# A change to a kernel

A Trainium2 kernel in raw Bass. Each change is traced through the code before it is run; then its result is given, and at the end why.

## The kernel

This version passes the check below. Parts that the changes do not touch are left out, as marked.

~~~python
from contextlib import ExitStack
import concourse.bass as bass
from concourse import mybir
F32 = mybir.dt.float32
BF16 = mybir.dt.bfloat16
I32 = mybir.dt.int32
ALU = mybir.AluOpType
ACT = mybir.ActivationFunctionType
AX = mybir.AxisListType
ENG = mybir.EngineType
P = 128
D = 128
# ... lines 13 to 16 left out
BLOCKS = -(-NODES // P)
# ... lines 18 to 20 left out
FULL_TILES = EDGES // P
TAIL_EDGES = EDGES - FULL_TILES * P
CHUNKS = -(-(EDGE_TILES + BLOCKS - 1) // P)
STEPS = CHUNKS * P
BATCH = 16
GROUP = 4
GPB = BATCH // GROUP
NBATCH = STEPS // BATCH
PAD_DST = BLOCKS * P
AW = D + 1
# ... lines 31 to 36 left out
    def sb(self, name, shape, dt=F32):
        return self.stack.enter_context(self.nc.sbuf_tensor(self.tag + name, shape, dt))
# ... lines 39 to 47 left out
    def sem(self, name):
        self.sems.append(self.stack.enter_context(self.nc.semaphore(self.tag + name)))
        return self.sems[-1]
# ... lines 51 to 61 left out
def over_partitions(ap):
    return ap.partition_broadcast(P)
def row(ap):
    return ap.rearrange("(a n) -> a n", a=1)
def make_constants(nc, C):
    with ExitStack() as st:
        K = Kit(nc, st, "c_")
# ... lines 69 to 74 left out
        def _(pool):
            pool.memset(C.ident[:, :], 0.0).then_inc(filled, 1)
# ... lines 77 to 87 left out
def plan_steps(nc, C, src, dst, etype, weight, gw, gb):
    with ExitStack() as st:
        K = Kit(nc, st, "p_")
# ... lines 91 to 104 left out
        tile_i = K.sb("tile_i", [P, CHUNKS], I32)
# ... lines 106 to 111 left out
        col_i = K.sb("col_i", [P, 2, P], I32)
        col_f = K.sb("col_f", [P, 2, P])
        wcol = K.sb("wcol", [P, 2, P])
        gf = K.sb("gf", [P, 2, 3, P])
        gwb = K.sb("gwb", [P, 2 * LAYERS])
        facts_t = K.sb("facts_t", [4 * CHUNKS, P])
        now = K.sb("now", [NBATCH, 4, BATCH])
# ... lines 119 to 125 stand in the diff
        turned_ps = [K.ps(f"turned_ps{i}", [P, 3, P]) for i in range(2)]
        first_ps = [K.ps(f"first_ps{i}", [P, P]) for i in range(2)]
        padded = K.sem("padded")
        loaded = K.sem("loaded")
        stored = K.sem("stored")
        counted = K.sem("counted")
# ... lines 132 to 140 left out
        rows_stored = K.sem("rows_stored")
# ... lines 142 to 151 left out
        rest = FULL_TILES - full_c * P
        fields = [src, dst, etype, weight.bitcast(I32)]
        @block.gpsimd
        def _(pool):
# ... lines 156 to 159 left out
            pool.iota(start_i[:, :], [[P, BLOCKS + 1]], 0, 0).then_inc(counted, 1)
            pool.iota(step_i[:, :], [[P, CHUNKS]], 0, 1).then_inc(counted, 1)
# ... lines 162 to 168 left out
        def _(sp):
            sp.wait_ge(padded, 3)
            for f, a in enumerate(fields):
                sp.dma_start(edges[:, 0:full_c, f, :],
                             a[0:full_c * P * P].rearrange("(c p e) -> p c e", p=P, e=P)).then_inc(loaded, 16)
                sp.dma_start(edges[0:rest, full_c, f, :],
                             a[full_c * P * P:FULL_TILES * P].rearrange("(p e) -> p e", e=P)).then_inc(loaded, 16)
                sp.dma_start(edges[rest:rest + 1, full_c, f, 0:TAIL_EDGES],
                             row(a[FULL_TILES * P:EDGES])).then_inc(loaded, 16)
            for i in range(LAYERS):
                sp.dma_start(gwb[:, 2 * i:2 * i + 1], over_partitions(row(gw[i:i + 1]))).then_inc(gate_in, 16)
                sp.dma_start(gwb[:, 2 * i + 1:2 * i + 2], over_partitions(row(gb[i:i + 1]))).then_inc(gate_in, 16)
            sp.dma_start(C.facts_tab[:, STEPS:STEPS + BATCH], zero[:, :]).then_inc(facts_stored, 16)
            sp.wait_ge(loaded, 16 * 3 * len(fields))
# ... lines 183 to 196 left out
            sp.dma_start(C.row_tab.rearrange("(c p) w -> p c w", p=P),
                         rows[:, :, :, :].rearrange("p c f e -> p c (f e)")).then_inc(rows_stored, 16)
            sp.dma_start(C.mask_tab.rearrange("(c p) w -> p c w", p=P),
                         masks[:, :, :, :].rearrange("p c f e -> p c (f e)")).then_inc(rows_stored, 16)
            bpc = P // BATCH
            for c in range(CHUNKS):
# ... lines 203 to 206 left out
                bs = slice(c * bpc, (c + 1) * bpc)
# ... lines 208 to 210 left out
                             col_f[:, c % 2, :].rearrange("p (b j) -> p b j", j=BATCH)).then_inc(done, 16)
                for f in range(3):
                    sp.dma_start(C.gate_tab[bs, :, f, :].rearrange("b p j -> p b j"),
                                 gf[:, c % 2, f, :].rearrange("p (b j) -> p b j", j=BATCH)).then_inc(done, 16)
# ... lines 215 to 221 stand in the diff
        @block.tensor
        def _(pe):
            pe.wait_ge(summed, 1)
            pe.matmul(count_ps[:, :], C.ones[:, :], below[:, :, :].rearrange("p f b -> p (f b)"),
                      start=True, stop=True).then_inc(turned, 1)
            pe.wait_ge(facts_ready, 2)
            pe.transpose(facts_ps[:, :], facts[:, :, :].rearrange("p f c -> p (f c)"), C.ident[:, :]
                         ).then_inc(facts_turned, 1)
            pe.wait_ge(rows_ready, 1)
            for c in range(CHUNKS):
                if c >= 2:
                    pe.wait_ge(copied, 3 * (c - 1))
                pe.transpose(turned_ps[c % 2][:, 0, :], src_f[:, c, :], C.ident[:, :])
                pe.transpose(turned_ps[c % 2][:, 1, :], dst_b[:, c, :], C.ident[:, :])
                pe.transpose(turned_ps[c % 2][:, 2, :], steps[:, c, 3, :].bitcast(F32), C.ident[:, :]
# ... lines 237 to 254 left out
        def _(dve):
# ... lines 256 to 260 left out
            dve.wait_ge(counted, 2)
            dve.wait_ge(loaded, 16 * 3 * len(fields))
# ... lines 263 to 274 left out
            dve.sem_inc(summed, 1)
# ... lines 276 to 307 left out
            done(dve.tensor_tensor(masks[:, :, 2, :], dst_g[:, :, :],
                                   dst_g[:, :, 0:1].to_broadcast([P, CHUNKS, P]), ALU.not_equal))
            flat = masks[:, :, :, :].rearrange("p c f e -> p (c f e)")
            dve.tensor_scalar(flat, flat, NEG, None, ALU.mult).then_inc(rows_ready, 1)
            dve.wait_ge(facts_turned, 1)
            dve.tensor_copy(facts_t[:, :], facts_ps[:, :]).then_inc(facts_copied, 1)
            for c in range(CHUNKS):
# ... lines 315 to 319 left out
                dve.tensor_copy(col_f[:, c % 2, :], turned_ps[c % 2][:, 1, :]).then_inc(copied, 1)
                dve.tensor_copy(wcol[:, c % 2, :], turned_ps[c % 2][:, 2, :]).then_inc(copied, 1)
                dve.wait_ge(first_done, c + 1)
                dve.tensor_scalar(gf[:, c % 2, 2, :], first_ps[c % 2][:, :], C.iota_part[:, 0:1], None,
# ... lines 324 to 330 stand in the diff
            done(dve.tensor_tensor(flags[:, 3, :], now[:, 0, :], nxt[:, 0, :], ALU.not_equal))
            done(dve.tensor_tensor(goes, goes, flags[:, 3, :], ALU.mult))
            done(dve.tensor_tensor(one, one, goes, ALU.mult))
            done(dve.tensor_tensor(same, same, one, ALU.max))
            dve.tensor_scalar(ag[:, 0, :], same, -NEG, NEG, ALU.mult, ALU.add)
            dve.tensor_scalar(ag[:, 1, :], goes, -NEG, NEG, ALU.mult, ALU.add).then_inc(last_ready, 1)
def load_node_rows(sp, acc, x, sem):
    sp.dma_start(acc[:, 0:FULL_BLOCKS, 0:D], x[0:FULL_BLOCKS * P, :].rearrange("(i p) d -> p i d", p=P)
                 ).then_inc(sem, 16)
    sp.dma_start(acc[0:TAIL_NODES, FULL_BLOCKS, 0:D], x[FULL_BLOCKS * P:NODES, :]).then_inc(sem, 16)
def layer_norm(nc, C, tag, x, skip):
    with ExitStack() as st:
        K = Kit(nc, st, tag)
        stats = K.sb("stats", [P, BLOCKS, 6])
        mv = K.sb("mv", [P, BLOCKS, 2])
        dev = K.sb("dev", [P, BLOCKS])
        rstd = K.sb("rstd", [P, BLOCKS])
        other = K.sb("other", [P, BLOCKS if skip else 1, D])
        loaded = K.sem("loaded")
        ready = K.sem("ready")
        added = K.sem("added")
        counted = K.sem("counted")
        aggregated = K.sem("aggregated")
# ... lines 354 to 359 stand in the diff
        acc = C.acc
        block = K.block()
        @block.gpsimd
        def _(pool):
            if skip:
                pool.memset(other[:, FULL_BLOCKS, :], 0.0).then_inc(ready, 1)
            else:
                pool.memset(acc[:, FULL_BLOCKS:BLOCKS + 1, :], 0.0).then_inc(ready, 1)
        @block.sync
        def _(sp):
# ... lines 370 to 391 stand in the diff
            dve.wait_ge(aggregated, BLOCKS)
            dve.tensor_scalar(dev[:, :], mv[:, :, 1], EPS, None, ALU.add).then_inc(shifted, 1)
# ... lines 394 to 411 stand in the diff
    done(dve.tensor_copy(mid, scratch))
    done(dve.tensor_tensor(lo, scratch, mid, ALU.subtract))
def relation_tables(nc, C, layer, rel_emb, a1w, a1b, a2w, a2b):
    with ExitStack() as st:
        K = Kit(nc, st, f"r{layer}_")
# ... lines 417 to 420 left out
        tab = K.sb("tab", [P, 2, D])
# ... lines 422 to 425 left out
        loaded = K.sem("loaded")
# ... lines 427 to 436 left out
        def _(sp):
            sp.wait_ge(cleared, 2)
            sp.dma_start(rel[:, 0, :], rel_emb[0:P, :]).then_inc(loaded, 16)
            sp.dma_start(rel[0:RELS - P, 1, :], rel_emb[P:RELS, :]).then_inc(loaded, 16)
            sp.dma_start(w[:, :], a1w[layer, D:2 * D, :]).then_inc(loaded, 16)
            sp.dma_start(b[:, :], over_partitions(row(a1b[layer, :]))).then_inc(loaded, 16)
            sp.dma_start(C.a2_slide[:, BATCH - 1:BATCH], a2w[layer, :].rearrange("(d a) -> d a", a=1)
                         ).then_inc(loaded, 16)
            sp.dma_start(C.a2_bias[:, :], over_partitions(row(a2b[layer:layer + 1]))).then_inc(loaded, 16)
            sp.wait_ge(loaded, 96)
        @block.tensor
        def _(pe):
            pe.wait_ge(loaded, 96)
            for c in range(2):
                pe.transpose(t_ps[:, c, :], rel[:, c, :], C.ident[:, :]).then_inc(turned, 1)
# ... lines 452 to 455 left out
        def _(dve):
# ... lines 457 to 463 left out
            dve.wait_ge(loaded, 96)
# ... lines 465 to 467 left out
            done(dve.tensor_tensor(tab[:, :, :], r_ps[:, :, :],
                                   b[:, :].unsqueeze(1).to_broadcast([P, 2, D]), ALU.add))
            split3(dve, scratch[:, :, :], tab[:, :, :],
                   *(C.rel_tab[:, :, s, :] for s in range(3)), done)
def node_tables(nc, C, layer, a1w, wv, bv, w0, b0):
    with ExitStack() as st:
        K = Kit(nc, st, f"n{layer}_")
        w = K.sb("w", [P, 4, D])
        bias = K.sb("bias", [P, 4, D])
# ... lines 477 to 483 stand in the diff
        loaded = K.sem("loaded")
        staged = K.sem("staged")
        turned = K.sem("turned")
# ... lines 487 to 495 stand in the diff
        sources = C.source_tab.rearrange("(i p) d -> i p d", p=P)
        @block.sync
        def _(sp):
            sp.wait_ge(cleared, 1)
            sp.dma_start(w[:, 0, :], a1w[layer, 0:D, :]).then_inc(loaded, 16)
            sp.dma_start(w[:, 1, :], wv[layer, :, :]).then_inc(loaded, 16)
            sp.dma_start(w[:, 2, :], a1w[layer, 2 * D:3 * D, :]).then_inc(loaded, 16)
            sp.dma_start(w[:, 3, :], w0[layer, :, :]).then_inc(loaded, 16)
            sp.dma_start(bias[:, 1, :], over_partitions(row(bv[layer, :]))).then_inc(loaded, 16)
            sp.dma_start(bias[:, 3, :], over_partitions(row(b0[layer, :]))).then_inc(loaded, 16)
            with sp.Fori(0, BLOCKS // 2) as pair:
                i = pair * 2
                for n in range(2):
                    sp.wait_ge(biased, i + (n + 3))
                    sp.dma_start(sources[bass.ds(i + n, 1), :, :].rearrange("a p d -> (a p) d"),
                                 out[:, n, 0:2, :].rearrange("p f d -> p (f d)")).then_inc(stored[n], 16)
                    sp.dma_start(own[bass.ds(i + n, 1), :, :].rearrange("a p d -> (a p) d"),
                                 out[:, n, 3, :]).then_inc(stored[n], 16)
            for n in range(2):
# ... lines 515 to 536 stand in the diff
            pe.wait_ge(loaded, 96)
            pe.wait_ge(staged, 1)
            pe.transpose(xt_ps[0][:, :], x_now[:, 0, :], C.ident[:, :]).then_inc(turned, 1)
            with pe.Fori(0, BLOCKS // 2) as pair:
                i = pair * 2
                for n in range(2):
                    pe.wait_ge(staged, i + (n + 2))
                    pe.transpose(xt_ps[1 - n][:, :], x_now[:, 1 - n, :], C.ident[:, :]).then_inc(turned, 1)
                    pe.wait_ge(copied, i + (n + 1))
                    pe.wait_ge(biased, i + (n + 1))
# ... lines 547 to 549 left out
        def _(act):
            act.activation(x_now[:, 0, :], C.acc[:, 0, 0:D], ACT.Copy).then_inc(staged, 1)
            with act.Fori(0, BLOCKS // 2) as pair:
                i = pair * 2
                for n in range(2):
                    act.activation(x_now[:, 1 - n, :], C.acc[:, bass.ds(i + (n + 1), 1), 0:D]
# ... lines 556 to 560 left out
        def _(dve):
            dve.sem_inc(biased, 2)
            dve.wait_ge(loaded, 96)
            def emit(i):
# ... lines 565 to 579 stand in the diff
    if not isinstance(value, int) or value > 0:
        engine.wait_ge(sem, value)
def wait_alone(engine, sem, value, passed):
    if isinstance(value, int):
        waits(engine, sem, value)
        return
    engine.wait_ge(sem, value)
    engine.sem_inc(passed, 1)
def run_batches(engine, emit):
    for k0 in (0, 2):
        for par in range(2):
            k = k0 + par
            emit(k0, par, True, k >= 1, k >= 2)
    with engine.Fori(2, NBATCH // 2) as pair:
        for par in range(2):
            emit(pair * 2, par, True, True, True)
    emit(NBATCH, 0, False, True, True)
    emit(NBATCH, 1, False, False, True)
def attention(nc, C, layer):
    with ExitStack() as st:
        K = Kit(nc, st, f"a{layer}_")
        index = K.sb("index", [P, 2, BATCH], I32)
        blk_q = K.sb("blk_q", [1, 2, BATCH], I32)
        blk_acc = K.sb("blk_acc", [1, 2, BATCH], I32)
# ... lines 604 to 607 left out
        row_sb = K.sb("row_sb", [P, 2, GROUP, 2, P], BF16)
        got = K.sb("got", [P, 2, GROUP, 2, D])
        hot = K.sb("hot", [P, 2, 3, GROUP, P], BF16)
# ... lines 611 to 614 left out
        before = K.sb("before", [BATCH, P])
        after = K.sb("after", [BATCH, P])
# ... lines 617 to 627 left out
        z_ps = [K.ps(f"z_ps{i}", [P, GROUP * P]) for i in range(2)]
# ... lines 629 to 632 left out
        index_in = [K.sem(f"index_in{i}") for i in range(2)]
        norm_in = [K.sem(f"norm_in{i}") for i in range(2)]
        sums_in = [K.sem(f"sums_in{i}") for i in range(2)]
        rows_in = [K.sem(f"rows_in{i}") for i in range(2)]
        got_in = [K.gather_sem(C.root, f"got_in{i}") for i in range(2 * GROUP)]
        cleared = K.sem("cleared")
        passed = K.sem("passed")
        hot_ready = K.sem("hot_ready")
        z_ready = K.sem("z_ready")
        rel_ready = K.sem("rel_ready")
# ... lines 643 to 649 left out
        step_added = K.sem("step_added")
        norm_step = K.sem("norm_step")
        norm_turned = K.sem("norm_turned")
        prob_ready = K.sem("prob_ready")
# ... lines 654 to 659 stand in the diff
                k = k0 + par
                if logits:
# ... lines 662 to 668 stand in the diff
                    g = C.gate_tab[bass.ds(k - 1, 1), :, :, :].rearrange("b p f j -> (b p) f j")
                    sp.dma_start(gate[:, q, 0, :], g[:, layer, :]).then_inc(norm_in[q], 16)
                    sp.dma_start(gate[:, q, 1, :], g[:, 2, :]).then_inc(norm_in[q], 16)
                    sp.dma_start(mask[:, q, :, :].rearrange("s f e -> s (f e)"),
                                 C.mask_tab[bass.ds(k * BATCH - BATCH, BATCH), :]).then_inc(norm_in[q], 16)
                    sp.dma_start(carry_tab[:, q, :, :].rearrange("a f j -> a (f j)"),
                                 C.carry_tab[bass.ds(k - 1, 1), :, :].rearrange("b f j -> b (f j)")
                                 ).then_inc(norm_in[q], 16)
                if sums:
# ... lines 678 to 684 stand in the diff
                        sp.dma_start(row_sb[:, g % 2, :, :, :].rearrange("p s f e -> p (s f e)"),
# ... lines 686 to 691 stand in the diff
            pool.memset(carried[:, :, :], NEG).then_inc(cleared, 1)
            def emit(k0, par, logits, norm, sums):
                if not logits:
                    return
                k = k0 + par
                pool.wait_ge(index_in[par], k0 * 16 + 32)
                for g in range(GPB):
                    wait_alone(pool, msg_ready, k * GPB + (g - 1), passed)
                    for j in range(GROUP):
                        n = g % 2 * GROUP + j
                        pool.indirect_dma_start(
                            got[:, g % 2, j, :, :].rearrange("p f d -> p (f d)"), None, C.source_tab,
                            bass.IndirectOffsetOnAxis(ap=index[:, par, g * GROUP + j:g * GROUP + j + 1], axis=0)
# ... lines 705 to 707 left out
        def _(pe):
            def emit(k0, par, logits, norm, sums):
                k = k0 + par
                q = 1 - par
                if logits:
                    wait_alone(pe, index_in[par], k0 * 16 + 32, passed)
# ... lines 714 to 720 stand in the diff
                            for s in range(3):
                                pe.matmul(z_ps[g % 2][:, :], C.rel_tab[:, c, s, :],
# ... lines 723 to 736 stand in the diff
                        pe.matmul(small_ps[0:1, 0, :], before[:, P - 1:P], C.ident[0:BATCH, 0:BATCH],
                                  start=True, stop=True).then_inc(norm_turned, 1)
                    if norm and g == 2:
                        wait_alone(pe, norm_step, k * NS + (6 - NS), passed)
                        pe.matmul(small_ps[0:BATCH, 1, 0:1], carried[0:1, q, 0:BATCH], C.ones[0:1, 0:1],
                                  start=True, stop=True).then_inc(norm_turned, 1)
                    if norm and g == 3:
                        pe.wait_ge(norm_step, k * NS + (10 - NS))
                        wait_alone(pe, prob_ready, k, passed)
                        pe.matmul(small_ps[:, 2, :], prob[:, :], C.ident[0:BATCH, 0:BATCH], start=True, stop=True)
                        pe.matmul(small_ps[:, 3, :], C.ones[0:BATCH, :], diag[:, :], start=True, stop=True
                                  ).then_inc(norm_turned, 1)
                    if sums:
                        pe.wait_ge(sel_ready, grp + (1 - 2 * GPB))
                        pe.wait_ge(msg_scaled, grp + (1 - 2 * GPB))
                        for j in range(GROUP):
                            if j % 2 == 0:
                                waits(pe, step_added, k * BATCH + (g * GROUP + j - 2 * BATCH - 2))
# ... lines 755 to 758 left out
                    if logits:
                        waits(pe, msg_ready, grp - 1)
# ... lines 761 to 766 left out
                        mm.then_inc(rel_ready, 1)
                        pe.wait_ge(lrelu_ready, grp + 1)
                        if g == 0:
                            waits(pe, norm_step, (k - 1) * NS + 1 if norm else 0)
                        for j in range(GROUP):
                            n = g * GROUP + j
                            mm = pe.matmul(logit_ps[:, :], C.a2_slide[:, BATCH - 1 - n:2 * BATCH - 1 - n],
                                           lrelu[:, g % 2, j, :], start=(n == 0), stop=(n == BATCH - 1),
                                           skip_group_check=True)
# ... lines 776 to 778 left out
        def _(act):
            def emit(k0, par, logits, norm, sums):
                k = k0 + par
                q = 1 - par
                for g in range(GPB):
# ... lines 784 to 792 left out
                    if logits:
                        act.wait_ge(z_ready, k * GPB + (g + 1))
                        waits(act, logit_ready, k * GPB + (g - 1))
                        act.activation(lrelu[:, g % 2, :, :].rearrange("p j e -> p (j e)"), z_ps[g % 2][:, :],
# ... lines 797 to 800 left out
                    if norm and g == 3:
                        act.wait_ge(norm_step, k * NS)
                        waits(act, step_added, k * BATCH - 2 * BATCH)
                        act.activation(shrink[:, q, :], shrink_log[:, :], ACT.Exp).then_inc(shrink_ready, 1)
            run_batches(act, emit)
        @block.vector
# ... lines 807 to 812 stand in the diff
                def step(ins, n):
                    ins.then_inc(norm_step, 1)
                    dve.wait_ge(norm_step, k * NS + (n - NS))
# ... lines 816 to 829 stand in the diff
                        waits(dve, pair_summed, (k * BATCH + (g * GROUP - 2 * BATCH - GROUP)) // 2
                              if isinstance(k, int) else k * (BATCH // 2) + (g * GROUP - 2 * BATCH - GROUP) // 2)
                        dve.tensor_tensor(sel[:, g % 2, :, :], C.iota_free[:, :].unsqueeze(1).to_broadcast([P, GROUP, P]),
                                          dstc[:, par, g * GROUP:(g + 1) * GROUP].unsqueeze(2).to_broadcast([P, GROUP, P]),
                                          ALU.is_equal).then_inc(sel_ready, 1)
                    if norm and g == 0:
                        dve.wait_ge(norm_in[q], k0 * 32 + 64 * par)
                        dve.wait_ge(logit_ready, k * GPB)
                        step(dve.tensor_scalar(logit[:, :], logit_ps[:, :], C.a2_bias[0:BATCH, 0:1], None,
                                               ALU.add), 1)
                    if logits:
                        dve.wait_ge(z_scaled, grp + 1)
# ... lines 842 to 856 stand in the diff
                    if logits:
                        dve.wait_ge(rel_ready, grp + 1)
                        dve.tensor_tensor(msg[:, par, g * GROUP:(g + 1) * GROUP, 0:D], got[:, g % 2, :, 1, :],
                                          rel_ps[g % 2][:, :].rearrange("p (j d) -> p j d", d=D), ALU.mult
                                          ).then_inc(msg_ready, 1)
                    if norm and g == 0:
                        step(dve.tensor_tensor_scan(before[:, :], mask[:, q, 0, :], logit[:, :], NEG,
                                                    ALU.add, ALU.max), 2)
                        step(dve.tensor_tensor_scan(after[:, ::-1], mask[:, q, 1, ::-1], logit[:, ::-1], NEG,
                                                    ALU.add, ALU.max), 3)
                        step(dve.tensor_tensor(top[:, :], before[:, :], after[:, :], ALU.max), 4)
                    if norm and g == 1:
                        dve.tensor_copy(carried[:, q, 0:1], carried[:, par, BATCH:BATCH + 1])
                        dve.wait_ge(norm_turned, k * 3 - 2)
                        step(dve.tensor_tensor(last[:, :], small_ps[0:1, 0, :], carry_tab[:, q, 1, :], ALU.add), 5)
                        step(dve.tensor_tensor_scan(carried[:, q, 1:BATCH + 1], carry_tab[:, q, 0, :], last[:, :],
                                                    carried[:, q, 0:1], ALU.add, ALU.max), 6)
# ... lines 874 to 887 left out
def combine(nc, C, layer):
    with ExitStack() as st:
        K = Kit(nc, st, f"m{layer}_")
# ... lines 891 to 893 left out
        loaded = [K.sem(f"loaded{i}") for i in range(2)]
        inverted = K.sem("inverted")
        scaled = K.sem("scaled")
        added = K.sem("added")
        clipped = K.sem("clipped")
# ... lines 899 to 902 left out
        def _(sp):
            for r in range(rounds):
                if r >= 2:
                    sp.wait_ge(added, r - 1)
                sp.dma_start(own[:, r % 2, :, :], own_v[r]).then_inc(loaded[r % 2], 16)
        @block.vector
        def _(dve):
            dve.tensor_scalar(inv[:, :], C.acc[:, 0:BLOCKS, D], 1e-16, None, ALU.add).then_inc(inverted, 1)
# ... lines 911 to 913 left out
            for r in range(rounds):
                a = C.acc[:, r * chunk:(r + 1) * chunk, 0:D]
                dve.tensor_tensor(a, a, inv[:, r * chunk:(r + 1) * chunk].unsqueeze(2)
                                  .to_broadcast([P, chunk, D]), ALU.mult).then_inc(scaled, 1)
                dve.wait_ge(scaled, r + 1)
                dve.wait_ge(loaded[r % 2], 16 * (r // 2 + 1))
                dve.tensor_tensor(a, a, own[:, r % 2, :, :], ALU.add).then_inc(added, 1)
        @block.scalar
        def _(act):
            for r in range(rounds):
                act.wait_ge(added, r + 1)
                a = C.acc[:, r * chunk:(r + 1) * chunk, 0:D]
                act.activation(a, a, ACT.Relu).then_inc(clipped, 1)
def neighbour_sums(nc, C):
    with ExitStack() as st:
        K = Kit(nc, st, "s_")
        depth = 2
        index = K.sb("index", [P, 2, BATCH], I32)
        blk = K.sb("blk", [1, 2, BATCH], I32)
        dstc = K.sb("dstc", [P, 2, BATCH])
        got = K.sb("got", [P, GPB, GROUP, AW])
        sel = K.sb("sel", [P, 2, GROUP, P])
        sum_ps = [K.ps(f"sum_ps{i}", [P, 2, 2 * P]) for i in range(2)]
        tabs_in = [K.sem(f"tabs_in{i}") for i in range(2)]
        got_in = [K.gather_sem(C.root, f"got_in{i}") for i in range(BATCH)]
        cleared = K.sem("cleared")
        passed = K.sem("passed")
        sel_ready = K.sem("sel_ready")
# ... lines 942 to 947 stand in the diff
            with engine.Fori(1, NBATCH // 2) as pair:
                for par in range(2):
                    emit(pair * 2, par)
        @block.sync
        def _(sp):
            def emit(k0, par):
                k = k0 + par
                waits(sp, step_added, k * BATCH - BATCH)
                sp.dma_start(index[:, par, :], C.index_tab[bass.ds(k, 1), :, :]
# ... lines 957 to 963 stand in the diff
            pool.memset(got[:, :, :, D], 1.0).then_inc(cleared, 1)
            def emit(k0, par):
                k = k0 + par
                pool.wait_ge(tabs_in[par], k0 * 24 + 48)
                for g in range(GPB):
                    wait_alone(pool, pair_summed, k * (BATCH // 2) + (g * GROUP - BATCH + GROUP) // 2, passed)
                    for j in range(GROUP):
                        n = g * GROUP + j
                        pool.indirect_dma_start(
                            got[:, g, j, 0:D], None, C.h_tab,
                            bass.IndirectOffsetOnAxis(ap=index[:, par, n:n + 1], axis=0)).then_inc(got_in[n], 16)
            batches(pool, emit)
        @block.tensor
        def _(pe):
            pe.wait_ge(cleared, 2)
            def emit(k0, par):
                k = k0 + par
                for g in range(GPB):
                    pe.wait_ge(sel_ready, k * GPB + (g + 1))
                    for j in range(GROUP):
                        n = g * GROUP + j
                        pe.wait_ge(got_in[n], k * 16 + 16)
                        if j % 2 == 0:
                            waits(pe, step_added, k * BATCH + (n - 2))
                        mm = pe.matmul(sum_ps[j // 2][:, j % 2, 0:AW], sel[:, g % 2, j, :], got[:, g, j, :],
# ... lines 989 to 993 left out
        def _(dve):
            dve.memset(C.acc[:, :, :], 0.0).then_inc(cleared, 1)
            dve.wait_ge(cleared, 2)
            def emit(k0, par):
                k = k0 + par
                dve.wait_ge(tabs_in[par], k0 * 24 + 48)
                for g in range(GPB):
                    waits(dve, pair_summed, k * (BATCH // 2) + (g * GROUP - GROUP) // 2)
# ... lines 1002 to 1014 stand in the diff
    with ExitStack() as st:
        K = Kit(nc, st, "f_")
        w = K.sb("w", [P, D])
# ... lines 1018 to 1026 left out
        loaded = K.sem("loaded")
# ... lines 1028 to 1030 left out
        scaled = K.sem("scaled")
        added = K.sem("added")
# ... lines 1033 to 1036 left out
        biased = K.sem("biased")
# ... lines 1038 to 1043 left out
        def _(sp):
            sp.dma_start(w[:, :], w1[:, :]).then_inc(loaded, 16)
            sp.dma_start(bias[:, :], over_partitions(row(b1))).then_inc(loaded, 16)
            sp.dma_start(h[:, :, :], h_v[0]).then_inc(h_in, 16)
            sp.dma_start(skip[:, :, :], C.skip_tab.rearrange("(i p) d -> p i d", p=P)).then_inc(skip_in, 16)
            sp.wait_ge(added, 1)
# ... lines 1050 to 1056 left out
        def _(pe):
            pe.wait_ge(loaded, 32)
            pe.wait_ge(staged, 1)
            pe.transpose(xt_ps[0][:, :], x_now[:, 0, :], C.ident[:, :]).then_inc(turned, 1)
            with pe.Fori(0, BLOCKS // 2) as pair:
                i = pair * 2
                for n in range(2):
                    pe.wait_ge(staged, i + (n + 2))
                    pe.transpose(xt_ps[1 - n][:, :], x_now[:, 1 - n, :], C.ident[:, :]).then_inc(turned, 1)
                    pe.wait_ge(copied, i + (n + 1))
                    pe.wait_ge(biased, i + (n + 1))
                    pe.matmul(out_ps[n][:, :], xt[:, n, :], w[:, :], start=True, stop=True).then_inc(projected, 1)
        @block.scalar
        def _(act):
            act.wait_ge(added, 2)
            act.activation(x_now[:, 0, :], C.acc[:, 0, 0:D], ACT.Copy).then_inc(staged, 1)
            with act.Fori(0, BLOCKS // 2) as pair:
                i = pair * 2
                for n in range(2):
# ... lines 1076 to 1078 left out
                    act.wait_ge(biased, i + (n + 1))
                    act.activation(xt[:, n, :], xt_ps[n][:, :], ACT.Copy).then_inc(copied, 1)
        @block.vector
        def _(dve):
            dve.sem_inc(biased, 2)
            dve.tensor_scalar(inv[:, :], C.acc[:, 0:BLOCKS, D], 1.0, None, ALU.max).then_inc(inverted, 1)
# ... lines 1085 to 1087 left out
            for r in range(2):
                a = C.acc[:, r * half:(r + 1) * half, 0:D]
                dve.tensor_tensor(a, a, inv[:, r * half:(r + 1) * half].unsqueeze(2)
                                  .to_broadcast([P, half, D]), ALU.mult).then_inc(scaled, 1)
                dve.wait_ge(scaled, r + 1)
                dve.wait_ge(h_in, 16 * (r + 1))
                dve.tensor_tensor(a, a, h[:, :, :], ALU.add).then_inc(added, 1)
            dve.wait_ge(loaded, 32)
            dve.wait_ge(skip_in, 16)
            with dve.Fori(0, BLOCKS // 2) as pair:
                i = pair * 2
                for n in range(2):
                    dve.wait_ge(projected, i + (n + 1))
                    dve.tensor_tensor(lin[:, n, :], out_ps[n][:, :], bias[:, :], ALU.add).then_inc(biased, 1)
                    dve.wait_ge(biased, i + (n + 3))
                    s = skip[:, bass.ds(i + n, 1), :].rearrange("p a d -> p (a d)")
                    dve.scalar_tensor_tensor(out=s, in0=lin[:, n, :], scalar=0.0, in1=s, op0=ALU.max,
                                             op1=ALU.add).then_inc(finished, 1)
def gnn(nc, x, src, dst, etype, weight, rel_emb, wv, bv, w0, b0, a1w, a1b, a2w, a2b, gw, gb, w1, b1, out):
    class C:
        pass
    with ExitStack() as st:
        K = Kit(nc, st)
        C.root = K
        def dram(name, shape, dt=F32):
            return nc.dram_tensor(name, shape, dt, kind="Internal").ap()
        C.edge_tab = dram("edge_tab", [STEPS, 4 * P], I32)
        C.facts_tab = dram("facts_tab", [4, STEPS + BATCH])
        C.row_tab = dram("row_tab", [STEPS, 2 * P], BF16)
        C.mask_tab = dram("mask_tab", [STEPS, 3 * P])
        C.index_tab = dram("index_tab", [NBATCH, P, BATCH], I32)
# ... lines 1119 to 1125 stand in the diff
        C.skip_tab = dram("skip_tab", [BLOCKS * P, D])
        C.ident = K.sb("ident", [P, P])
        C.ones = K.sb("ones", [P, P])
        C.iota_free = K.sb("iota_free", [P, P])
        C.iota_part = K.sb("iota_part", [P, 2])
        make_constants(nc, C)
        plan_steps(nc, C, src, dst, etype, weight, gw, gb)
        C.acc = K.sb("acc", [P, BLOCKS + 1, AW])
        layer_norm(nc, C, "l0_", x, False)
        with ExitStack() as att:
            A = Kit(nc, att)
            C.node_q = A.sb("node_q", [P, BLOCKS + 1, 3, D], BF16)
# ... lines 1138 to 1166 left out
~~~

## The check

Each version is built for the chip and then run in the instruction-level simulator with its race detector on. The run must end, and the outputs must be finite and agree with the reference within bounds. A version can fail by a data race, a semaphore race, a deadlock, NaN or inf, wrong values, a read of memory that it has not written, or a refusal by the build. The simulator fills memory that was never written with NaN and refuses most reads of bytes that still belong to an earlier tile.

## Change 1, to the kernel above

~~~diff
--- before.py
+++ after.py
@@ -119,7 +119,7 @@
         nxt = K.sb("nxt", [NBATCH, 3, BATCH])
         flags = K.sb("flags", [NBATCH, 4, BATCH])
         ag = K.sb("ag", [NBATCH, 2, BATCH])
-        blk_i = K.sb("blk_i", [NBATCH, BATCH], I32)
+        blk_i = K.sb("blk_i", [NBATCH, 2, BATCH], I32)
         zero = K.sb("zero", [4, BATCH])
         count_ps = K.ps("count_ps", [P, 2 * BLOCKS])
         facts_ps = K.ps("facts_ps", [4 * CHUNKS, P])
@@ -215,7 +215,8 @@
             sp.wait_ge(last_ready, 1)
             sp.dma_start(C.carry_tab.rearrange("b f j -> b (f j)"),
                          ag[:, :, :].rearrange("b f j -> b (f j)")).then_inc(rows_stored, 16)
-            sp.dma_start(C.block_tab, blk_i[:, :]).then_inc(rows_stored, 16)
+            sp.dma_start(C.block_tab.rearrange("b f j -> b (f j)"),
+                         blk_i[:, :, :].rearrange("b f j -> b (f j)")).then_inc(rows_stored, 16)
             sp.wait_ge(rows_stored, 64)
             for n in range(2):
                 sp.wait_ge(cols_stored[n], 16 * 5 * ((CHUNKS + 1 - n) // 2))
@@ -324,7 +325,8 @@
                                   ALU.is_equal).then_inc(selected, 1)
             dve.wait_ge(facts_back, 16 * 7)
             same, goes, one = flags[:, 0, :], flags[:, 1, :], flags[:, 2, :]
-            dve.tensor_copy(blk_i[:, :], now[:, 3, :])
+            dve.tensor_scalar(blk_i[:, 0, :], now[:, 3, :], float(3 * D), None, ALU.mult)
+            dve.tensor_scalar(blk_i[:, 1, :], now[:, 3, :], float(AW), None, ALU.mult)
             dve.tensor_tensor(same, now[:, 0, :], nxt[:, 0, :], ALU.is_equal)
             dve.tensor_tensor(goes, now[:, 2, :], nxt[:, 1, :], ALU.is_equal)
             dve.tensor_tensor(one, now[:, 1, :], now[:, 2, :], ALU.is_equal)
@@ -354,6 +356,7 @@
         shifted = K.sem("shifted")
         rooted = K.sem("rooted")
         inverted = K.sem("inverted")
+        centred = K.sem("centred")
         scaled = K.sem("scaled")
         clipped = K.sem("clipped")
         stored = K.sem("stored")
@@ -370,22 +373,25 @@
             sp.wait_ge(ready, 1)
             load_node_rows(sp, other if skip else acc, x, loaded)
             if skip:
-                sp.wait_ge(added, BLOCKS)
+                sp.wait_ge(added, BLOCKS // 7)
                 sp.dma_start(C.skip_tab.rearrange("(i p) d -> p i d", p=P), other[:, :, :]).then_inc(stored, 16)
-                sp.wait_ge(clipped, BLOCKS)
+                sp.wait_ge(clipped, BLOCKS // 7)
                 sp.dma_start(C.h_tab.rearrange("(i p) d -> p i d", p=P), acc[:, 0:BLOCKS, 0:D]).then_inc(stored, 16)
                 sp.wait_ge(stored, 32)
+        per = 7
         @block.vector
         def _(dve):
-            dve.wait_ge(loaded, 32)
             tgt = other if skip else acc
-            with dve.Fori(0, BLOCKS, 1) as i:
+            with dve.Fori(0, BLOCKS // per) as r:
+                dve.wait_ge(loaded, 32)
+                part = tgt[:, bass.ds(r * per, per), 0:D]
                 if skip:
-                    dve.tensor_tensor(other[:, bass.ds(i, 1), :], other[:, bass.ds(i, 1), :],
-                                      acc[:, bass.ds(i, 1), 0:D], ALU.add).then_inc(added, 1)
-                    dve.wait_ge(added, i + 1)
-                dve.bn_stats(stats[:, bass.ds(i, 1), :].rearrange("p a s -> p (a s)"),
-                             tgt[:, bass.ds(i, 1), 0:D].rearrange("p a d -> p (a d)")).then_inc(counted, 1)
+                    dve.tensor_tensor(part, part, acc[:, bass.ds(r * per, per), 0:D], ALU.add).then_inc(added, 1)
+                    dve.wait_ge(added, r + 1)
+                for i in range(per):
+                    dve.bn_stats(stats[:, bass.ds(r * per + i, 1), :].rearrange("p a s -> p (a s)"),
+                                 tgt[:, bass.ds(r * per + i, 1), 0:D].rearrange("p a d -> p (a d)")
+                                 ).then_inc(counted, 1)
             dve.wait_ge(counted, BLOCKS)
             for i in range(BLOCKS):
                 dve.bn_aggr(mv[:, i, :], stats[:, i, :]).then_inc(aggregated, 1)
@@ -394,18 +400,21 @@
             dve.wait_ge(rooted, 1)
             dve.reciprocal(rstd[:, :], dev[:, :]).then_inc(inverted, 1)
             dve.wait_ge(inverted, 1)
-            with dve.Fori(0, BLOCKS, 1) as i:
-                dve.tensor_scalar(acc[:, bass.ds(i, 1), 0:D], tgt[:, bass.ds(i, 1), 0:D],
-                                  mv[:, bass.ds(i, 1), 0:1].rearrange("p a b -> p (a b)"),
-                                  rstd[:, bass.ds(i, 1)], ALU.subtract, ALU.mult).then_inc(scaled, 1)
+            for r in range(BLOCKS // per):
+                rs = slice(r * per, (r + 1) * per)
+                dve.tensor_tensor(acc[:, rs, 0:D], tgt[:, rs, 0:D], mv[:, rs, 0:1].to_broadcast([P, per, D]),
+                                  ALU.subtract).then_inc(centred, 1)
+                dve.wait_ge(centred, r + 1)
+                dve.tensor_tensor(acc[:, rs, 0:D], acc[:, rs, 0:D],
+                                  rstd[:, rs].unsqueeze(2).to_broadcast([P, per, D]), ALU.mult).then_inc(scaled, 1)
         @block.scalar
         def _(act):
             act.wait_ge(shifted, 1)
             act.activation(dev[:, :], dev[:, :], ACT.Sqrt).then_inc(rooted, 1)
-            with act.Fori(0, BLOCKS, 1) as i:
-                act.wait_ge(scaled, i + 1)
-                act.activation(acc[:, bass.ds(i, 1), 0:D], acc[:, bass.ds(i, 1), 0:D], ACT.Relu
-                               ).then_inc(clipped, 1)
+            for r in range(BLOCKS // per):
+                act.wait_ge(scaled, r + 1)
+                part = acc[:, r * per:(r + 1) * per, 0:D]
+                act.activation(part, part, ACT.Relu).then_inc(clipped, 1)
 def split3(dve, scratch, src, hi, mid, lo, done):
     done(dve.tensor_copy(hi, src))
     done(dve.tensor_tensor(scratch, src, hi, ALU.subtract))
@@ -477,7 +486,7 @@
         x_now = K.sb("x_now", [P, 2, D])
         xt = K.sb("xt", [P, 2, P])
         out = K.sb("out", [P, 2, 4, D])
-        rest = K.sb("rest", [P, 1, D])
+        rest = K.sb("rest", [P, 2, D])
         xt_ps = [K.ps(f"xt_ps{i}", [P, P]) for i in range(2)]
         out_ps = [K.ps(f"out_ps{i}", [P, 4 * D]) for i in range(2)]
         cleared = K.sem("cleared")
@@ -487,9 +496,7 @@
         copied = K.sem("copied")
         projected = K.sem("projected")
         biased = K.sem("biased")
-        split = K.sem("split")
         split_step = K.sem("split_step")
-        passed = K.sem("passed")
         stored = [K.sem(f"stored{i}") for i in range(2)]
         block = K.block()
         own = C.own_tab.rearrange("(i p) d -> i p d", p=P)
@@ -515,22 +522,8 @@
                 sp.wait_ge(stored[n], 32 * (BLOCKS // 2))
         @block.gpsimd
         def _(pool):
-            pool.sem_inc(split, 2)
             pool.memset(bias[:, :, :], 0.0).then_inc(cleared, 1)
             pool.memset(C.node_q[:, BLOCKS, :, :], 0.0)
-            with pool.Fori(0, BLOCKS // 2) as pair:
-                i = pair * 2
-                for n in range(2):
-                    wait_alone(pool, biased, i + (n + 3), passed)
-                    q = out[:, n, 2:3, :]
-                    hi, mid, lo = (C.node_q[:, bass.ds(i + n, 1), s, :] for s in range(3))
-                    pool.tensor_copy(hi, q).then_inc(split_step, 1)
-                    wait_alone(pool, split_step, i * 3 + (3 * n + 1), passed)
-                    pool.tensor_tensor(rest[:, :, :], q, hi, ALU.subtract).then_inc(split_step, 1)
-                    wait_alone(pool, split_step, i * 3 + (3 * n + 2), passed)
-                    pool.tensor_copy(mid, rest[:, :, :]).then_inc(split_step, 1)
-                    wait_alone(pool, split_step, i * 3 + (3 * n + 3), passed)
-                    pool.tensor_tensor(lo, rest[:, :, :], mid, ALU.subtract).then_inc(split, 1)
         @block.tensor
         def _(pe):
             pe.sem_inc(projected, 2)
@@ -565,15 +558,24 @@
                 for n in range(2):
                     dve.wait_ge(projected, i + (n + 3))
                     waits(dve, stored[n], i * 16)
-                    dve.wait_ge(split, i + (n + 1))
                     dve.tensor_tensor(out[:, n, :, :], out_ps[n][:, :].rearrange("p (f d) -> p f d", d=D),
                                       bias[:, :, :], ALU.add).then_inc(biased, 1)
+                q = out[:, :, 2, :]
+                hi, mid, lo = (C.node_q[:, bass.ds(i, 2), s, :] for s in range(3))
+                dve.wait_ge(biased, i + 4)
+                dve.tensor_copy(hi, q).then_inc(split_step, 1)
+                dve.wait_ge(split_step, i * 2 + 1)
+                dve.tensor_tensor(rest[:, :, :], q, hi, ALU.subtract).then_inc(split_step, 1)
+                dve.wait_ge(split_step, i * 2 + 2)
+                dve.tensor_copy(mid, rest[:, :, :]).then_inc(split_step, 1)
+                dve.wait_ge(split_step, i * 2 + 3)
+                dve.tensor_tensor(lo, rest[:, :, :], mid, ALU.subtract).then_inc(split_step, 1)
             emit(0)
             with dve.Fori(1, BLOCKS // 2) as pair:
                 emit(pair * 2)
-def fetch_blocks(engine, tab, at):
+def fetch_places(engine, tab, at, most):
     _, vals = engine.bass.values_load_multi_w_load_instructions(
-        tab[0:1, at:at + GROUP], engines=[engine.engine], min_val=0, max_val=BLOCKS,
+        tab[0:1, at:at + GROUP], engines=[engine.engine], min_val=0, max_val=most,
         skip_runtime_bounds_check_because="plan_steps counts at most BLOCKS pair ends")
     return vals
 def waits(engine, sem, value):
@@ -654,6 +656,8 @@
         shrink_ready = K.sem("shrink_ready")
         NS = 13
         block = K.block()
+        node_q = C.node_q[:, :, :, :].rearrange("p b s d -> p (b s d)")
+        acc = C.acc[:, :, :].rearrange("p b w -> p (b w)")
         @block.sync
         def _(sp):
             def emit(k0, par, logits, norm, sums):
@@ -662,7 +666,7 @@
                     waits(sp, msg_ready, k * GPB - GPB)
                     sp.dma_start(index[:, par, :], C.index_tab[bass.ds(k, 1), :, :]
                                  .rearrange("b p j -> (b p) j")).then_inc(index_in[par], 16)
-                    sp.dma_start(blk_q[0:1, par, :], C.block_tab[bass.ds(k, 1), :]).then_inc(index_in[par], 16)
+                    sp.dma_start(blk_q[0:1, par, :], C.block_tab[bass.ds(k, 1), 0, :]).then_inc(index_in[par], 16)
                 if norm:
                     q = 1 - par
                     waits(sp, norm_step, k * NS - 2 * NS)
@@ -678,7 +682,7 @@
                     waits(sp, step_added, k * BATCH - 3 * BATCH)
                     sp.dma_start(dstc[:, par, :], C.dst_tab[bass.ds(k - 2, 1), :, :]
                                  .rearrange("b p j -> (b p) j")).then_inc(sums_in[par], 16)
-                    sp.dma_start(blk_acc[0:1, par, :], C.block_tab[bass.ds(k - 2, 1), :]).then_inc(sums_in[par], 16)
+                    sp.dma_start(blk_acc[0:1, par, :], C.block_tab[bass.ds(k - 2, 1), 1, :]).then_inc(sums_in[par], 16)
                 if logits:
                     for g in range(GPB):
                         waits(sp, hot_ready, k * GPB + (g - 1))
@@ -686,6 +690,10 @@
                                      over_partitions(C.row_tab[bass.ds(k * BATCH + g * GROUP, GROUP), :]
                                                      .rearrange("(a s) w -> a (s w)", a=1))
                                      ).then_inc(rows_in[g % 2], 16)
+                elif par == 0:
+                    sp.dma_start(row_sb[:, 0, :, :, :].rearrange("p s f e -> p (s f e)"),
+                                 over_partitions(C.row_tab[0:GROUP, :].rearrange("(a s) w -> a (s w)", a=1))
+                                 ).then_inc(rows_in[0], 16)
             run_batches(sp, emit)
         @block.gpsimd
         def _(pool):
@@ -714,7 +722,7 @@
                 for g in range(GPB):
                     grp = k * GPB + g
                     if logits:
-                        blk = fetch_blocks(pe, blk_q[:, par, :], g * GROUP)
+                        place = fetch_places(pe, blk_q[:, par, :], g * GROUP, BLOCKS * 3 * D)
                         pe.wait_ge(hot_ready, grp + 1)
                         waits(pe, lrelu_ready, grp - 1)
                         for c in range(2):
@@ -723,14 +731,14 @@
                                           hot[:, g % 2, c, :, :].rearrange("p j e -> p (j e)"),
                                           start=(c == 0 and s == 0), stop=False, skip_group_check=True)
                         for j in range(GROUP):
-                            z = z_ps[g % 2][:, j * P:(j + 1) * P]
                             for s in range(3):
-                                pe.matmul(z, C.node_q[:, bass.ds(blk[j], 1), s, :].rearrange("p a d -> p (a d)"),
+                                pe.matmul(z_ps[g % 2][:, j * P:(j + 1) * P], node_q[:, bass.ds(place[j] + s * D, D)],
                                           hot[:, g % 2, 2, j, :], start=False, stop=False, skip_group_check=True)
+                        for j in range(GROUP):
                             pe.wait_ge(got_in[g % 2 * GROUP + j], k0 * (16 * GPB // 2)
                                        + (par * GPB // 2 + g // 2 + 1) * 16)
-                            last_mm = pe.matmul(z, got[:, g % 2, j, 0, :], C.ident[:, :], start=False,
-                                                stop=True, skip_group_check=True)
+                            last_mm = pe.matmul(z_ps[g % 2][:, j * P:(j + 1) * P], got[:, g % 2, j, 0, :],
+                                                C.ident[:, :], start=False, stop=True, skip_group_check=True)
                         last_mm.then_inc(z_ready, 1)
                     if norm and g == 1:
                         wait_alone(pe, norm_step, k * NS + (2 - NS), passed)
@@ -807,6 +815,16 @@
         def _(dve):
             dve.memset(C.acc[:, :, :], 0.0).then_inc(cleared, 1)
             dve.wait_ge(cleared, 2)
+            def one_hots(k0, par, g):
+                dve.wait_ge(rows_in[g % 2], k0 * (16 * GPB // 2) + (par * GPB // 2 + g // 2 + 1) * 16)
+                waits(dve, rel_ready, (k0 + par) * GPB + (g - 1))
+                types = row_sb[:, g % 2, :, 0, :]
+                nodes = row_sb[:, g % 2, :, 1, :]
+                dve.tensor_scalar(hot[:, g % 2, 0, :, :], types, C.iota_part[:, 0:1], None, ALU.is_equal)
+                dve.tensor_scalar(hot[:, g % 2, 1, :, :], types, C.iota_part[:, 1:2], None, ALU.is_equal)
+                dve.tensor_scalar(hot[:, g % 2, 2, :, :], nodes, C.iota_part[:, 0:1], None, ALU.is_equal
+                                  ).then_inc(hot_ready, 1)
+            one_hots(0, 0, 0)
             def emit(k0, par, logits, norm, sums):
                 k = k0 + par
                 q = 1 - par
@@ -816,14 +834,7 @@
                 for g in range(GPB):
                     grp = k * GPB + g
                     if logits:
-                        dve.wait_ge(rows_in[g % 2], k0 * (16 * GPB // 2) + (par * GPB // 2 + g // 2 + 1) * 16)
-                        waits(dve, rel_ready, grp - 1)
-                        types = row_sb[:, g % 2, :, 0, :]
-                        nodes = row_sb[:, g % 2, :, 1, :]
-                        dve.tensor_scalar(hot[:, g % 2, 0, :, :], types, C.iota_part[:, 0:1], None, ALU.is_equal)
-                        dve.tensor_scalar(hot[:, g % 2, 1, :, :], types, C.iota_part[:, 1:2], None, ALU.is_equal)
-                        dve.tensor_scalar(hot[:, g % 2, 2, :, :], nodes, C.iota_part[:, 0:1], None, ALU.is_equal
-                                          ).then_inc(hot_ready, 1)
+                        one_hots(k0, par, g + 1)
                     if sums:
                         if g == 0:
                             dve.wait_ge(sums_in[par], k0 * 16)
@@ -842,15 +853,17 @@
                         act_z = lrelu[:, g % 2, :, :].rearrange("p j e -> p (j e)")
                         dve.tensor_tensor(act_z, z_ps[g % 2][:, :], act_z, ALU.max).then_inc(lrelu_ready, 1)
                     if sums:
-                        blk = fetch_blocks(dve, blk_acc[:, par, :], g * GROUP)
+                        place = fetch_places(dve, blk_acc[:, par, :], g * GROUP, BLOCKS * AW)
+                        before_it = [dve.snap(k * BATCH + (g * GROUP + j - 2 * BATCH)) if not isinstance(k, int) else
+                                     k * BATCH + (g * GROUP + j - 2 * BATCH) for j in range(GROUP)]
                         if g == 0:
                             dve.wait_ge(shrink_ready, k - 1)
                         for j in range(GROUP):
                             n = g * GROUP + j
                             if j % 2 == 0:
                                 dve.wait_ge(pair_summed, k * (BATCH // 2) + (n - 2 * BATCH) // 2 + 1)
-                            waits(dve, step_added, k * BATCH + (n - 2 * BATCH))
-                            a = C.acc[:, bass.ds(blk[j], 1), :].rearrange("p a d -> p (a d)")
+                            waits(dve, step_added, before_it[j])
+                            a = acc[:, bass.ds(place[j], AW)]
                             dve.scalar_tensor_tensor(out=a, in0=a, scalar=shrink[:, par, n:n + 1],
                                                      in1=sum_ps[j // 2][:, j % 2, 0:AW], op0=ALU.mult,
                                                      op1=ALU.add).then_inc(step_added, 1)
@@ -942,6 +955,7 @@
         pair_summed = K.sem("pair_summed")
         step_added = K.sem("step_added")
         block = K.block()
+        acc = C.acc[:, :, :].rearrange("p b w -> p (b w)")
         def batches(engine, emit):
             for par in range(2):
                 emit(0, par)
@@ -957,7 +971,7 @@
                              .rearrange("b p j -> (b p) j")).then_inc(tabs_in[par], 16)
                 sp.dma_start(dstc[:, par, :], C.dst_tab[bass.ds(k, 1), :, :]
                              .rearrange("b p j -> (b p) j")).then_inc(tabs_in[par], 16)
-                sp.dma_start(blk[0:1, par, :], C.block_tab[bass.ds(k, 1), :]).then_inc(tabs_in[par], 16)
+                sp.dma_start(blk[0:1, par, :], C.block_tab[bass.ds(k, 1), 1, :]).then_inc(tabs_in[par], 16)
             batches(sp, emit)
         @block.gpsimd
         def _(pool):
@@ -1002,13 +1016,13 @@
                     dve.tensor_tensor(sel[:, g % 2, :, :], C.iota_free[:, :].unsqueeze(1).to_broadcast([P, GROUP, P]),
                                       dstc[:, par, g * GROUP:(g + 1) * GROUP].unsqueeze(2).to_broadcast([P, GROUP, P]),
                                       ALU.is_equal).then_inc(sel_ready, 1)
-                    vals = fetch_blocks(dve, blk[:, par, :], g * GROUP)
+                    place = fetch_places(dve, blk[:, par, :], g * GROUP, BLOCKS * AW)
                     for j in range(GROUP):
                         n = g * GROUP + j
                         if j % 2 == 0:
                             dve.wait_ge(pair_summed, k * (BATCH // 2) + (n // 2 + 1))
                         waits(dve, step_added, k * BATCH + n)
-                        a = C.acc[:, bass.ds(vals[j], 1), :].rearrange("p a d -> p (a d)")
+                        a = acc[:, bass.ds(place[j], AW)]
                         dve.tensor_tensor(a, a, sum_ps[j // 2][:, j % 2, 0:AW], ALU.add).then_inc(step_added, 1)
             batches(dve, emit)
 def finish(nc, C, w1, b1, out):
@@ -1119,7 +1133,7 @@
         C.dst_tab = dram("dst_tab", [NBATCH, P, BATCH])
         C.gate_tab = dram("gate_tab", [NBATCH, P, 3, BATCH])
         C.carry_tab = dram("carry_tab", [NBATCH, 2, BATCH])
-        C.block_tab = dram("block_tab", [NBATCH, BATCH], I32)
+        C.block_tab = dram("block_tab", [NBATCH, 2, BATCH], I32)
         C.source_tab = dram("source_tab", [BLOCKS * P, 2 * D])
         C.own_tab = dram("own_tab", [BLOCKS * P, D])
         C.h_tab = dram("h_tab", [BLOCKS * P, D])
~~~

### Trace

1. Hunks in order.
- `blk_i` and `block_tab` grow to two planes, the block number times `3*D` and times `AW`.
- `layer_norm` works in groups of 7 blocks, with the new semaphore `centred`.
- `node_tables`: Pool's split moves to Vector, `rest` becomes [P,2,D], and `split` and `passed` go.
- `fetch_places` takes a bound, and `node_q` and `acc` become flat views.
- SP's attention `emit` gains an `elif par == 0` DMA into `row_sb[:, 0]`.
- PE's z matmuls become two loops.
- Vector gets `one_hots`, called one group ahead.
- `before_it` is snapped.
- `neighbour_sums` uses the flat places.

2. Block table. Both `tensor_scalar` lines write `blk_i` on Vector before the op that increments `last_ready`, and SP waits for that. A place is an integer product far below 2^24, so fp32 holds it exactly. `rows_stored` receives row, mask, carry and block, 4*16 = 64, as waited. The readers take plane 0 for queries and plane 1 for acc in both kernels. Each slice `[ds(k,1), plane, :]` is [1,16], matching `blk_q[0:1, par, :]`.

3. layer_norm. Does every trip count agree? `added` rises once per group and is waited at r+1; SP waits for `BLOCKS // 7`. `counted` rises 7 per trip and is waited at BLOCKS, which needs BLOCKS divisible by 7. The line giving NODES is left out, so this cannot be checked. In the second pass, r=0 subtracts, waits for `centred` 1, multiplies and raises `scaled` to 1; Activation waits for 1 and clips the same slice. With `skip`, `tgt` is `other`, which the DMA to skip_tab only reads. The in-place case reads mv after `aggregated` and rstd after `inverted`. The order holds.

4. node_tables. `biased` starts at 2. For i=0 the two adds bring it to 4 and the wait is i+4 = 4; for i=2 it is 6. `split_step` rises 4 per pair: waits 1,2,3 at i=0, 5,6,7 at i=2, and 2i+3 at the last pair. Can the next pair overwrite `rest` while the last `lo` reads it? The write follows wait 2i+1, which includes the previous `lo` increment, so it cannot. `out` is overwritten only after `split_step` showed both of its readers finished, and after `stored[n]` reached 16i. Pool's memset touches only block BLOCKS. The removed `split` wait guarded Pool's read of `out`, which no longer exists.

5. Flat views. Row b of `node_q` starts at b*384 and slice s at +s*128, length 128: the old operand. `acc` at b*129, length 129, is the old row. Bounds BLOCKS*384 and BLOCKS*129 leave the spare block inside the tensor. `before_it` evaluates the same expression as the old wait.

6. PE z loops. All node matmuls now precede the `got` waits. The columns of the bank are distinct, and the first type matmul starts the bank with start=True for its whole width. The last matmul still increments `z_ready`. Every `got_in` wait precedes its read.

7. `one_hots` ahead, k=k0+par, g+1. For g=3 the argument is 4: the rows_in[0] wait is 32*k0 + (2*par+3)*16 = 32k+48, the next batch's first load. The `rel_ready` wait is 4k+3, so group 4k+2, the last user of hot slot 0, is done. At k=0, g=0 the call concerns group 1: rows_in[1] at 16, rel wait 0 skipped. Could SP be held back by Vector? SP's batch k+1 needs msg_ready 4k, norm_step 13(k-1) and step_added 16(k-2), all reached before Vector's g=3 wait in batch k. Its row load for group 4k+4 needs hot_ready 4k+3, already at 4k+4. No cycle.

8. End of the run, N = NBATCH. In batch N-1, g=3, Vector calls `one_hots` for group 4N, which needs rows_in[0] = 32N+16. The new `elif` supplies that load when emit(N, 0, False, True, True) runs. The count matches, so there is no hang.

9. Which wait protects `row_sb[:, 0]` from this extra load? The ordinary path has `waits(sp, hot_ready, k * GPB + (g - 1))`. For group 4N it would be 4N-1, meaning that group 4N-2, the last reader of slot 0, has finished. The `elif` branch contains only the `dma_start`.

10. Do SP's other waits imply it? SP's last row load, k=N-1 and g=3, waited for hot_ready 4(N-1)+2 = 4N-2, covering groups 0 to 4N-3 only. In emit(N,0), norm waits `norm_step` 13(N-2), reached at the end of Vector's batch N-2. Sums waits `step_added` 16(N-3), also from batch N-2. Vector reads group 4N-2 from `row_sb[:, 0]` through `one_hots(k0, par, 2)`, issued in batch N-1 at g=1. No SP wait reaches that point.

11. Follow it. SP issues the load of group 4N-2 into slot 0 after hot_ready 4N-3, the load of 4N-1 into slot 1 after 4N-2, then a few small DMAs and the extra load of rows 0 to 3 into slot 0. Vector has then finished group 4N-3 only and must still read slot 0 for 4N-2. The extra write is unordered with that read. It is also unordered with the earlier DMA's write, for which SP never waits on rows_in[0]. The Trainium skill's DMA page says that a shared issuing queue does not order two DMAs' writes and that only the completion semaphore does.

12. The same pair shares rows_in[0]. Vector's wait for group 4N-2 is 32(N-1)+32 = 32N, and increments of the extra load could fill it early, which the DMA page also warns of. This is a secondary semaphore fault of the same cause; the memory overlap appears as soon as the extra DMA is issued.

13. Forecast. The flat places, the split on Vector and the prefetch counts hold. The unguarded extra load into `row_sb[:, 0]` is unordered on every schedule, against the DVE read of group 4N-2 and the prior DMA write. A data race is expected first, with a semaphore race on rows_in[0] as the close alternative.

Verdict before the run: it fails with a data race (chance of passing: 7 in 100).

### Result

The version failed with a data race.

~~~text
RaceCondition: Single-core race (core 0)
WRITE(a0_row_sb) without proper synchronization with prior op WRITE(a0_row_sb) that updates a0_rows_in0 to 3328, but this WRITE only waited on a0_rows_in0 >= 3312. Both are SDMA packets (numbered per (queue, engine) ring, over the whole run, in the order their producers registered them): prior is packets on HWDGE queue of SP (qSPDynamicHW) engines 0,1,2,3,4,5,6,7,8,9,10,11,12,13,14,15 (#1546 on engine 0); current is packets on HWDGE queue of SP (qSPDynamicHW) engines 0,1,2,3,4,5,6,7,8,9,10,11,12,13,14,15 (#1554 on engine 0): same ring (engine 0), but no packet from #1546 up to (not including)  [cut]
Prior Instruction I-1623 :  SP DMACopy out=[dt.bfloat16@a0_row_sb_set:[[2048, 128], [1, 1024]], R64[SP_bcreg0_lo:SP_bcreg0_hi]] in=[dt.bfloat16@row_tab_set:R[SP_tmp_1621][[0, 128], [1, 1024]], R64[SP_bcreg0_lo:SP_bcreg0_hi]] queue=qSPDynamicHW mode=Copy oob_is_err=True cce_op=AluOpType.bypass single_packet=False ant_dge_precooked=True  update:S[a0_rows_in0]+=16
Current Instruction I-1644 :  SP DMACopy out=[dt.bfloat16@a0_row_sb_set:[[2048, 128], [1, 1024]]] in=[dt.bfloat16@row_tab_set:[[0, 128], [1, 1024]]] queue=qSPDynamicHW mode=Copy oob_is_err=True cce_op=AluOpType.bypass single_packet=False ant_dge_precooked=True  update:S[a0_rows_in0]+=16
~~~

## Trying a fix

Steps 9 to 11 found this fault. I-1644 is the `elif par == 0` load; I-1623 loads group 4N-2 into `row_sb[:, 0]`. Since 3328 = 32N, N is 104; the known 3312 stops one load short. The message's ring explanation is cut. The branch needs `hot_ready` at 4N-1.

~~~diff
--- before.py
+++ after.py
@@ -692,4 +692,5 @@
                                      ).then_inc(rows_in[g % 2], 16)
                 elif par == 0:
+                    waits(sp, hot_ready, k * GPB - 1)
                     sp.dma_start(row_sb[:, 0, :, :, :].rearrange("p s f e -> p (s f e)"),
                                  over_partitions(C.row_tab[0:GROUP, :].rearrange("(a s) w -> a (s w)", a=1))
~~~

At `hot_ready` 4N-1 Vector has waited for `rows_in[0]` at 32N and read slot 0 for group 4N-2, so the old write, that read and the counted increments all precede the extra load. Vector reaches that count in batch N-1 at g=1 without this load, so no cycle arises. No memory is added. The remaining risk is a fault in later code that the early stop hid, such as in the sums or the second layer. Chance of passing: 89 in 100.

The patched version passed the check.

The pass confirms that the missing `hot_ready` wait was the fault; the patched version was not run on a chip. The patch cures it: the extra load now waits for the same count that an ordinary load of group 4N would, so no surplus order is added. It gives up only the extra load's freedom to start earlier; the prefetch one group ahead and the rest of the change stay. The feared later fault did not show.

## Why change 1 failed

The rule that decides it is the Trainium skill's on DMA: two DMAs of one queue are not ordered in their writes, and only the full completion count shows that data has landed. Before the change every row load passed `waits(sp, hot_ready, k * GPB + (g - 1))`, and no load followed the last batch's.

A chip is exposed too: by the page the two writes may land in either order, and by the code nothing holds the extra write until Vector has read group 4N-2, so rows 0 to 3 may replace rows that Vector still needs. Whether the last batch holds real edges is not printed.

The trace in hindsight. The forecast was right. Steps 9 to 11 decided it, and step 11 also named the pair that the message reports, the extra write against the "earlier DMA's write". Step 3 rested on the left-out NODES line; the pass of the patched version settles that the groups of 7 fit. Step 2 takes program order on Vector as enough for `blk_i` before `last_ready`, while the `done` helper is not printed; the simulator's pass raises no objection there. The second fault, step 12's early fill of `rows_in[0]`, was not reported; in the patched version the same wait on `hot_ready` removes it, since Vector has passed its own wait for that count first.

To carry over. When a prefetch one group ahead needs a dummy load at the end of the run, check that this load, like the ordinary loads, is ordered after the last reader of its slot, by the same wait or by another that implies it, since a DMA queue's order protects neither the earlier write nor a compute engine's read of it, as Vector's here.
